# A change to a kernel

A Trainium2 kernel in raw Bass. Each change is traced through the code before it is run; then its result is given, and at the end why.

## The inputs

The reference program's inputs, by name, type and shape:

~~~text
L0_attn_x: float32 [4, 512, 256]
L0_attn_Wx: float32 [512, 256]
L0_attn_Wz: float32 [512, 256]
L0_attn_WB: float32 [8192, 256]
L0_attn_WC: float32 [8192, 256]
L0_attn_Wdt: float32 [64, 256]
L0_attn_Wlam: float32 [64, 256]
L0_attn_Wth: float32 [4096, 256]
L0_attn_A_log: float32 [64]
L0_attn_Bn_w: float32 [128]
L0_attn_Cn_w: float32 [128]
L0_attn_B_bias: float32 [64, 128]
L0_attn_C_bias: float32 [64, 128]
L0_attn_Wout: float32 [256, 512]
L0_ffn_Wr: float32 [64, 256]
L0_ffn_Wg: float32 [64, 256, 96]
L0_ffn_Wu: float32 [64, 256, 96]
L0_ffn_Wd: float32 [64, 96, 256]
~~~

## The kernel

This version passes the check below. Parts that the changes do not touch are left out, as marked.

~~~python
from contextlib import ExitStack
import numpy as np
import concourse.bass as bass
from concourse import mybir
F32 = mybir.dt.float32
F32R = mybir.dt.float32r
ALU = mybir.AluOpType
ACT = mybir.ActivationFunctionType
AX_X = mybir.AxisListType.X
P = 128
BATCH, SEQ, D = 4, 512, 256
SG = 2
# ... lines 13 to 20 left out
TT = SEQ // P
RT = SG * TT
NU = NT * SG
LAG = SG
NH, HP, NS = 64, 8, 128
NP = NH // 2
CL = 64
NC = SEQ // CL
DIN = NH * HP
KI = DIN // P
UN = 4
PW = 2 * HP
ROWW = 2 * SEQ + 32 * NC
BCW, THW = 4 * KD * P, KD * P
EPS_LN, EPS_NORM = 1e-5, 1e-6
MAGIC = 12582912.0
TWO_PI = 6.283185
class Signal:
    def __init__(self, every, ctx, nc, name, ahead=0, unit=1):
        self.sem, self.first, self.unit = ctx.enter_context(nc.semaphore(name)), 1 + ahead, unit
        every.append(self)
    def at(self, n):
        return n * self.unit + self.first
def split_matmul(e, dst, pairs, start, stop):
    n, c, ins = len(pairs) * 3, 0, None
    for (ah, al), (mh, ml) in pairs:
        for a, m in ((ah, mh), (al, mh), (ah, ml)):
            ins = e.matmul(dst, a, m, start=start and c == 0, stop=stop and c == n - 1,
# ... lines 49 to 51 left out
def build(nc, x_in, w_ffn, w_router, w_bc, w_th, w_x, w_z, w_dtl, w_dth, a_log, w_out, bias_in, norm_w_in,
          sel_ffn_in, ident_in, cst_in, out):
    with ExitStack() as ctx:
        signals = []
        def ev(name, ahead=0):
            return Signal(signals, ctx, nc, name, ahead)
# ... lines 58 to 61 left out
        bank = [ctx.enter_context(nc.psum_tensor(f"bank{i}", [P, SEQ], F32)) for i in range(8)]
        sb = sb_in(ctx)
# ... lines 64 to 67 left out
        std, rstd = sb("std", [P, TT]), sb("rstd", [P, TT])
        eps_ln, eps_nm, magic, half_pi = (sb(n, [P, 1]) for n in ("eps_ln", "eps_nm", "magic", "half_pi"))
# ... lines 70 to 73 left out
        CST = {}
        at_col = 0
        for n, w in (("shift_mask", SEQ), ("diag_mask", SEQ), ("last_row", 1), ("head_mask", 32 * (NC - 1)),
                     ("chunk_mask", P), ("row_sel", P), ("one_hot", P + 6)):
# ... lines 78 to 80 left out
        constant = lambda n: cst[:, CST[n][0]:CST[n][0] + CST[n][1]]
        row_sel = sb("row_sel", [P, P], F32R)
        one_hot = constant("one_hot")
        sel = sb("sel", [2 * GE, GT, P], F32R)
        with ExitStack() as ffn_ctx:
# ... lines 86 to 101 left out
            std1, rstd1 = sb("std1", [P, TT]), sb("rstd1", [P, TT])
        comb_dram = nc.dram_tensor("comb_dram", [NE, 2, SG, SEQ], F32R, kind="Internal").ap().bitcast(F32)
        attn_ctx = ctx
        sb = sb_in(attn_ctx)
        xbc = [sb(f"xbc{i}", [P, 4, SEQ]) for i in range(4)]
# ... lines 107 to 113 stand in the diff
        x1, x2 = sb("x1", [P, NH, TT, HP]), sb("x2", [P, NH, TT, HP])
# ... lines 115 to 121 stand in the diff
        dt_bc, al_bc = ([sb(f"{n}{i}", [P, SEQ]) for i in range(2)] for n in ("dt_bc", "al_bc"))
        end_bc = [sb(f"end_bc{i}", [P, 32 * NC]) for i in range(4)]
        rrow = sb("rrow", [P, 4, SEQ], F32R)
        wb_raw, th_raw = ([sb(f"{n}{i}", [P, w]) for i in range(2)] for n, w in (("wb_raw", BCW), ("th_raw", THW)))
# ... lines 126 to 131 left out
        bias = sb("bias", [P, NP, 4])
        norm_w = sb("norm_w", [P, 4])
        stdr = decay_t[0:8, :, :, :].rearrange("p k q a -> p (k q a)")
        rc_in, rc, rc_hi, rc_lo = sb("rc_in", [P, 32]), sb("rc", [P, 32]), sb("rc_hi", [P, 32], F32R), sb("rc_lo", [P, 32], F32R)
        dks = [xc[:, i, :] for i in range(2)]
        m1, m2 = sq[:, 0, :], sq[:, 1, :]
# ... lines 138 to 144 stand in the diff
        dect = rot[0][0:NH, 3, :]
        hrow = rot[1][0:NH, 0:3, :].rearrange("p a b -> p (a b)")[:, 0:ROWW]
        dtk = tmp[:, 0, :].rearrange("p (s t n) -> p s t n", s=2, t=TT)
        lamk = tmp[:, 1, :].rearrange("p (s t n) -> p s t n", s=2, t=TT)
        gam = tmp[:, 2, 0:TT * NH].rearrange("p (t n) -> p t n", t=TT)
        oml = tmp[:, 2, TT * NH:].rearrange("p (t n) -> p t n", t=TT)
        dlt = tmp[:, 3, 0:TT * NH].rearrange("p (t n) -> p t n", t=TT)
        coef = tmp[:, 3, TT * NH:].rearrange("p (t n) -> p t n", t=TT)
        silu_z = [sqt[:, 0, :], sqt[:, 1, :], sqs[:, 0, :], sqs[:, 1, :]]
        gated = rot[1]
        row_dram = nc.dram_tensor("row_dram", [NP, 2, ROWW], F32, kind="Internal").ap()
        rr_dram = [nc.dram_tensor(f"rr_dram{i}", [2, 8, SEQ], F32R, kind="Internal").ap().bitcast(F32) for i in range(2)]
# ... lines 157 to 159 left out
        e_init, e_phase = ev("e_init"), ev("e_phase")
        e_mean, e_xc, e_sq, e_var, e_std, e_rstd, e_xn, e_xh, e_xl = (
            ev(n) for n in "e_mean e_xc e_sq e_var e_std e_rstd e_xn e_xh e_xl".split())
        e_lg, e_sub, e_ex, e_chain, e_comb, e_ct, e_ch, e_cl = (
            ev(n) for n in "e_lg e_sub e_ex e_chain e_comb e_ct e_ch e_cl".split())
        e_hz = ev("e_hz")
        e_g, e_u, e_cb, e_down = ev("e_g"), ev("e_u"), ev("e_cb", 2 * GT), ev("e_down")
        e_silu, e_h1, e_h = ev("e_silu", 2), ev("e_h1", 2), ev("e_h", 2)
        e_hh, e_hl = ev("e_hh", LAG), ev("e_hl", LAG)
        e_wA, e_wP = ev("e_wA"), ev("e_wP")
        PHASES = 2 + SG
        e_xo = ev("e_xo")
# ... lines 172 to 179 left out
        e_rb = ev("e_rb")
        LN_TILES = [(xc, sq, xn, xh, xl, std, rstd, bank[2], bank[3]),
                    (xc1, sq1, xn1, xhs[1], xls[1], std1, rstd1, bank[4], bank[5])]
        def layernorm_pe(e, r, streams):
# ... lines 184 to 188 left out
            for r, x, xc, sq, xn, h, l, std, rstd, mb, vb in runs:
                e.wait_ge(e_sq.sem, e_sq.at(r + 1))
                for t in range(TT):
# ... lines 192 to 194 left out
            for r, x, xc, sq, xn, h, l, std, rstd, mb, vb in runs:
                e.wait_ge(e_rstd.sem, e_rstd.at(r + 1))
                for t in range(TT):
                    ins = e.matmul(mb[:, t * P:(t + 1) * P], rstd[:, t:t + 1].to_broadcast([P, P]), ident[:, :], start=True, stop=True)
                ins.then_inc(e_rb.sem, 1)
        def layernorm_dve(e, r, streams, between, f=None):
            runs = [(r + i, x) + LN_TILES[i] for i, x in enumerate(streams)]
            for r, x, xc, sq, xn, h, l, std, rstd, mb, vb in runs:
                e.wait_ge(e_mean.sem, e_mean.at(r + 1))
                for k in range(KD):
                    ins = e.tensor_tensor(xc[:, k, :], x(k), mb[:, :], ALU.subtract)
# ... lines 206 to 210 left out
            for r, x, xc, sq, xn, h, l, std, rstd, mb, vb in runs:
                e.wait_ge(e_rb.sem, e_rb.at(r + 1))
                for k in range(KD):
                    e.tensor_tensor(xn[:, k, 0:SEQ], xc[:, k, :], mb[:, :], ALU.mult).then_inc(e_xn.sem, 1)
            if f is None:
                return
            for s, (r, x, xc, sq, xn, h, l, std, rstd, mb, vb) in enumerate(runs):
                for k in range(KD):
                    e.wait_ge(e_xh.sem, e_xh.at(KD * (f * SG + s) + k + 1))
                    e.tensor_tensor(l[:, k, :], xn[:, k, 0:SEQ], h[:, k, :].bitcast(F32), ALU.subtract).then_inc(e_xl.sem, 1)
        def layernorm_act(e, r, streams, between, split=False):
            runs = [(r + i, x) + LN_TILES[i] for i, x in enumerate(streams)]
            for r, x, xc, sq, xn, h, l, std, rstd, mb, vb in runs:
                e.wait_ge(e_xc.sem, e_xc.at(r + 1))
                e.activation(sq[:, :, :], xc[:, :, :], ACT.Square).then_inc(e_sq.sem, 1)
            for r, x, xc, sq, xn, h, l, std, rstd, mb, vb in runs:
                e.wait_ge(e_var.sem, e_var.at(r + 1))
                e.activation(std[:, :], vb[:, 0:TT], ACT.Sqrt, bias=eps_ln[:, 0:1]).then_inc(e_std.sem, 1)
# ... lines 229 to 231 left out
            for r, x, xc, sq, xn, h, l, std, rstd, mb, vb in runs:
                for k in range(KD):
                    e.wait_ge(e_xn.sem, e_xn.at(KD * r + k + 1))
                    e.activation(h[:, k, :], xn[:, k, 0:SEQ], ACT.Copy).then_inc(e_xh.sem, 1)
        lgb, ctb = bank[0], [bank[1], bank[2]]
        def router_pe(e, s, r):
            e.wait_ge(e_xn.sem, e_xn.at(KD * (r + 1)))
            x = (xn, xn1)[s]
            for t in range(TT):
                for k in range(KD):
                    ins = e.matmul(lgb[:, (s * TT + t) * NE:(s * TT + t + 1) * NE], x[:, k, t * P:(t + 1) * P], wr_sb[:, k, :],
                                   start=k == 0, stop=k == KD - 1)
            ins.then_inc(e_lg.sem, 1)
        def comb_pe(e, f):
            e.wait_ge(e_comb.sem, e_comb.at(f + 1))
            e.nop(nofuse=True)
            for s in range(SG):
                for t in range(TT):
                    ins = e.transpose(ctb[s][0:NE, t * P:(t + 1) * P], comb[:, s * TT + t, :], ident[:, :])
            ins.then_inc(e_ct.sem, 1)
        CHAIN = 6
        def router_dve(e, f):
# ... lines 254 to 260 left out
            wide = lambda a: a[:, :].unsqueeze(2).to_broadcast([P, RT, NE])
            e.wait_ge(e_lg.sem, e_lg.at(SG * (f + 1)))
            step(e.tensor_reduce(lmax[:, :], logits, AX_X, ALU.max))
            e.tensor_tensor(lg[:, :, :], logits, wide(lmax), ALU.subtract).then_inc(e_sub.sem, 1)
# ... lines 265 to 272 left out
            step(e.scalar_tensor_tensor(wsel[:, :, :], rest[:, :, :], 0.0, ex[:, :, :], ALU.is_lt, ALU.mult))
            step(e.tensor_reduce(wsum[:, :], wsel[:, :, :], AX_X, ALU.add))
            step(e.reciprocal(wrec[:, :], wsum[:, :]))
            assert n[0] == CHAIN
            e.tensor_tensor(comb[:, :, :], wsel[:, :, :], wide(wrec), ALU.mult).then_inc(e_comb.sem, 1)
        def comb_dve(e, f):
            e.wait_ge(e_ch.sem, e_ch.at(f + 1))
            for s in range(SG):
                ins = e.tensor_tensor(comb_l[:, s, :], ctb[s][0:NE, :], comb_h[:, s, :].bitcast(F32), ALU.subtract)
# ... lines 282 to 316 left out
        def ffn_pe(e, f):
# ... lines 318 to 323 left out
            def group(g, G, it, first, last):
# ... lines 325 to 333 left out
                for i in range(GT):
                    if i == 0:
                        e.wait_ge(e_wP.sem, e_wP.at(GT * G + 2))
                    if i == 1:
                        e.wait_ge(e_wP.sem, e_wP.at(GT * G + 3))
                    start = first and g == 0 and i == 0
                    if start:
# ... lines 341 to 345 left out
                        for n in range(SG * KD):
                            e.matmul(bank[n][:, :], zero_w[:, :], xh[:, 0, :], start=True, stop=False, skip_group_check=True)
                        for s in range(SG):
                            down(2 * GT - 1, s)
                    for s in range(SG):
                        u = (G * GT + i) * SG + s
# ... lines 352 to 364 left out
        def ffn_start_act(e, f):
            e.wait_ge(a_wraw[0].sem, a_wraw[0].at(f * (NG // 2) + 1))
            for i in range(GT):
                e.activation(piece(w_hi[0], i), piece(w_raw[0], i), ACT.Copy).then_inc(e_wA.sem, 1)
        def ffn_act(e, f):
# ... lines 370 to 373 left out
            def group(g, G, it, first, last):
                for i in range(GT):
                    for s in range(SG):
                        u = (G * GT + i) * SG + s
# ... lines 378 to 386 left out
                        e.activation(h_hi[hslot(i, s)][:, :], hf[s][:, :], ACT.Copy).then_inc(e_hh.sem, 1)
                        if s or (last and g):
# ... lines 389 to 391 left out
                        if i < 2:
                            e.wait_ge(e_u.sem, e_u.at(SG * GT * G))
                        else:
                            e.wait_ge(e_down.sem, e_down.at(f * DOWNS + (it * 2 + g) * GT * SG + LAG))
                        e.activation(piece(w_hi[nx], i), piece(w_raw[nx], i), ACT.Copy).then_inc(e_wA.sem, 1)
            each_group(e, f, group)
        def ffn_pool(e, f):
            def lo(s, i):
                e.tensor_tensor(piece(w_lo[s], i), piece(w_raw[s], i), piece(w_hi[s], i).bitcast(F32), ALU.subtract).then_inc(e_wP.sem, 1)
# ... lines 401 to 403 left out
            def group(g, G, it, first, last):
                if not (last and g):
                    for i in range(GT):
                        e.wait_ge(e_wA.sem, e_wA.at(GT * (G + 1) + i + 1))
# ... lines 408 to 417 left out
        def ffn_dve(e, f):
            def group(g, G, it, first, last):
                for i in range(GT):
                    for s in range(SG):
                        u = (G * GT + i) * SG + s
                        e.wait_ge(e_silu.sem, e_silu.at(u + 1))
                        e.wait_ge(e_u.sem, e_u.at(u + 1))
                        e.tensor_tensor(h1[s][:, :], sg[s][:, :], up_bank[s][:, :], ALU.mult).then_inc(e_h1.sem, 1)
# ... lines 426 to 429 left out
                        e.tensor_tensor(hf[s][:, :], h1[s][:, :], gate_bank[s][:, :], ALU.mult).then_inc(e_h.sem, 1)
                        e.wait_ge(e_hh.sem, e_hh.at(u + 1))
                        e.tensor_tensor(h_lo[hslot(i, s)][:, :], hf[s][:, :],
                                                  h_hi[hslot(i, s)][:, :].bitcast(F32), ALU.subtract).then_inc(e_hl.sem, 1)
            each_group(e, f, group)
            e.wait_ge(e_down.sem, e_down.at((f + 1) * DOWNS))
            for s in range(SG):
                for m in range(KD):
                    ins = e.scalar_tensor_tensor(xs[:, s, m, :], acc(s, m)[:, :], 0.5, xs[:, s, m, :], ALU.mult, ALU.add)
# ... lines 439 to 442 left out
        def ffn_sp(e, f):
            def group(g, G, it, first, last):
                e.wait_ge(e_cb.sem, e_cb.at(SG * GT * (G - 1)))
# ... lines 446 to 448 left out
                if not last:
                    e.wait_ge(e_wP.sem, e_wP.at(GT * (G + 1)))
# ... lines 451 to 467 left out
        e_th, e_tu, e_cum = ev("e_th", 1), ev("e_tu"), ev("e_cum")
        e_rnd, e_nfr, e_afr, e_cs = ev("e_rnd"), ev("e_nfr"), ev("e_afr"), ev("e_cs")
        e_rB, e_rC, e_xb, e_xcc = ev("e_rB"), ev("e_rC", 2), ev("e_xb"), ev("e_xcc")
# ... lines 471 to 477 stand in the diff
        XBANK = [bank[0], bank[1]]
        SSB, YB = bank[2], bank[3]
        pair_w = lambda w, i, k: w[:, (i * KD + k) * P:(i * KD + k + 1) * P]
        xn_k = [xn[:, k, 0:SEQ] for k in range(KD)]
        y4 = lambda a: a.rearrange("p (k h d) -> p k h d", k=NC, h=2 * UN)
        xbanks = [bank[3], W[3], W[0], W[1]]
        def prep_pe(e, b, r):
# ... lines 485 to 489 left out
            for k in range(KD):
                ins = e.matmul(W[0][0:NH, :], wdth_sb[:, k, :], xn[:, k, 0:SEQ], start=k == 0, stop=k == KD - 1)
            for s in range(2):
                for t in range(TT):
                    for k in range(KD):
                        ins = e.matmul(W[1 + s][:, t * P:(t + 1) * P], xn[:, k, t * P + s:(t + 1) * P + s], wdtl_sb[:, k, :],
                                       start=k == 0, stop=k == KD - 1)
            ins.then_inc(e_p1.sem, 1)
# ... lines 498 to 508 stand in the diff
            for k in range(NC):
                ins = e.matmul(W[2][CL:P, k * CL:(k + 1) * CL], dect[:, k * CL:(k + 1) * CL], ident[0:NH, 0:NH],
                               start=True, stop=True)
            ins.then_inc(e_p5.sem, 1)
            A_pe(e, b * NP + 2, 2, b * (NP // 2) + 2)
        def prep_act(e, b):
            e.wait_ge(e_p1.sem, e_p1.at(b + 1))
            parts = ((sp_e[0:NH, 0, :], W[0][0:NH, :]), (tok(sp_e, 1), steps_of(0)), (tok(sp_e, 2), steps_of(1)))
# ... lines 517 to 524 left out
            e.activation(hm(sp_e), hm(sp_e), ACT.Exp, scale=-1.0)
            e.activation(tm(sp_e), tm(sp_e), ACT.Exp, scale=-1.0).then_inc(e_pc.sem, 1)
# ... lines 527 to 529 left out
            e.activation(neg_a[:, :], neg_a[:, :], ACT.Copy, scale=-1.0).then_inc(e_pc.sem, 1)
# ... lines 531 to 536 left out
            e.activation(alpha, dth, ACT.Exp, scale=neg_a[:, 0:1]).then_inc(e_pc.sem, 1)
# ... lines 538 to 540 left out
            src = W[2][CL:P, :].rearrange("p (k a q) -> p k q a", k=NC, a=2)
            e.activation(decay_t[CL:P, :, :, :], src, ACT.Copy).then_inc(e_p3.sem, 1)
        PREP_STEPS = 10
        e_pd, e_pu, e_p6 = ev("e_pd"), ev("e_pu"), ev("e_p6")
        sp_e, sp_u, sp_l = rot[1][:, 0:2, :], rot[1][:, 2:4, :], btr
        hm, tm = (lambda a: a[0:NH, 0, :]), (lambda a: a[:, 1, :])
        tok = lambda a, s: a[:, 1, (s - 1) * TT * NH:s * TT * NH].rearrange("p (t n) -> p t n", t=TT)
        steps_of = lambda s: W[1 + s][:, :].rearrange("p (t n) -> p t n", t=TT)[:, :, 0:NH]
        tail_of = lambda s: W[1 + s][:, :].rearrange("p (t n) -> p t n", t=TT)[:, :, NH:]
        def prep_dve(e, b):
            n = [0]
            def step(ins):
                ins.then_inc(e_pd.sem, 1)
# ... lines 554 to 560 stand in the diff
                ins = e.tensor_scalar(part(sp_u), part(sp_e), 1.0, None, ALU.add)
            ins.then_inc(e_pu.sem, 1)
            e.wait_ge(e_pu.sem, e_pu.at(b + 1))
# ... lines 564 to 569 stand in the diff
            step(ins)
            e.scalar_tensor_tensor(dth, W[0][0:NH, :], 0.0, sp_l[0:NH, 0, :], ALU.max, ALU.add).then_inc(e_p6.sem, 1)
# ... lines 572 to 577 stand in the diff
            step(e.tensor_tensor(alpha, alpha, alpha0, ALU.subtract))
            step(e.tensor_tensor_scan(dect, alpha0, alpha, 0.0, ALU.mult, ALU.add))
            e.tensor_copy(hrow[:, 0:SEQ], dth)
            e.tensor_copy(hrow[:, SEQ:2 * SEQ], alpha0)
            end_rows = hrow[:, 2 * SEQ:ROWW].rearrange("p (c k) -> p c k", k=NC)
# ... lines 583 to 588 stand in the diff
            step(e.tensor_tensor(coef, gam, dlt, ALU.add))
            assert n[0] == PREP_STEPS
            wide = lambda a, t: a[:, t, :].unsqueeze(2).to_broadcast([P, NH, HP])
            for t in range(TT):
                e.wait_ge(e_p2.sem, e_p2.at(TT * b + t + 1))
                src = xbanks[t][:, :].rearrange("p (n d) -> p n d", n=NH)
# ... lines 595 to 600 stand in the diff
                e.dma_start(th_raw[s][:, :], w_th[s]).then_inc(a_th[s].sem, 16)
                e.dma_start(wb_raw[s][:, :], w_bc[s]).then_inc(a_wb[s].sem, 16)
            for dst, src in ((wx_sb, w_x), (wdtl_sb, w_dtl), (wdth_sb, w_dth),
                             (bias, bias_in), (norm_w, norm_w_in), (neg_a, a_log)):
                e.dma_start(dst[:], src).then_inc(a_aw.sem, 16)
        def early_sp(e, b):
            for i in range(2):
                e.wait_ge(e_pj.sem, e_pj.at(4 * (b * NP + 1 + i)))
                e.nop(nofuse=True)
                e.dma_start(wb_raw[i][:, :], w_bc[2 + i]).then_inc(a_wb[i].sem, 16)
        def prep_sp(e, b):
            e.wait_ge(e_p4.sem, e_p4.at(b + 1))
            e.nop(nofuse=True)
            for a in range(2):
# ... lines 615 to 617 left out
                for kp in range(2):
                    dst = row_dram[:, kp, SEQ + a * (SEQ // 2):SEQ + (a + 1) * (SEQ // 2)]
                    s4 = hrow[r, SEQ:2 * SEQ].rearrange("p (t k c) -> p t k c", t=TT, k=2)
                    e.dma_start(dst.rearrange("q (t c) -> q t c", t=TT), s4[:, :, kp, :]).then_inc(a_roww.sem, 16)
# ... lines 622 to 627 left out
        def row_sp(e, dst, q, cols, sem):
            for a in range(2):
                src = row_dram[q] if isinstance(q, int) else row_dram[bass.ds(q, 1)].rearrange("a r w -> (a r) w")
                half = slice(CL * a, CL * a + CL)
                e.dma_start(dst[half, :], src[a:a + 1, cols].to_broadcast([CL, cols.stop - cols.start])).then_inc(sem, 16)
        def dt_sp(e, q, j):
            row_sp(e, dt_bc[j % 2], q, slice(0, SEQ), a_dt[j % 2].sem)
        def al_sp(e, q, j):
            row_sp(e, al_bc[j % 2], q, slice(SEQ, 2 * SEQ), a_al[j % 2].sem)
        def end_sp(e, q, j):
            row_sp(e, end_bc[j % 4], q, slice(2 * SEQ, ROWW), a_end[j % 4].sem)
        def T_pe(e, m, j, cnt):
            e.wait_ge(a_th[j % 2].sem, a_th[j % 2].at(cnt))
            e.wait_ge(e_bt.sem, e_bt.at(2 * (m - 2)))
            for k in range(KD):
                ins = e.matmul(W[2][:, :], pair_w(th_raw[j % 2], 0, k), xn_k[k], start=k == 0, stop=k == KD - 1)
            ins.then_inc(e_th.sem, 1)
# ... lines 645 to 663 stand in the diff
            e.activation(afr[:, :], nfr[:, :], ACT.Abs).then_inc(e_afr.sem, 1)
            e.activation(cs_sn[j % 2][:, 1, :], nfr[:, :], ACT.Sin, scale=-TWO_PI)
            e.wait_ge(e_afr.sem, e_afr.at(m + 1))
            e.activation(cs_sn[j % 2][:, 0, :], afr[:, :], ACT.Sin, scale=-TWO_PI, bias=half_pi[:, 0:1]).then_inc(e_cs.sem, 1)
        def A_pe(e, m, j, cnt, parts=range(4)):
# ... lines 669 to 675 stand in the diff
        def ss_pe(e, m, j):
            if j % 2 == 0:
                e.wait_ge(e_sr.sem, e_sr.at(m // 2 if isinstance(m, int) else m >> 1))
            for ty in range(2):
                e.wait_ge(e_sqs.sem, e_sqs.at(2 * m + ty + 1))
                c = (j % 2) * 2 + ty
                e.matmul(SSB[:, :], one_hot[:, 6 - 2 * c:6 - 2 * c + P], sqs[:, ty, :],
                         start=c == 0, stop=c == 3, skip_group_check=True).then_inc(e_ssm.sem, 1)
        def A_act(e, m, j, parts=range(4)):
            if parts[0] == 0:
                e.wait_ge(e_t.sem, e_t.at(2 * (m - 3)))
            for i in parts:
# ... lines 688 to 700 stand in the diff
            e.activation(stdr, SSB[0:8, :], ACT.Sqrt, scale=1.0 / NS, bias=eps_nm[0:8, 0:1]).then_inc(e_sr.sem, 1)
        def R_dve(e, gm):
# ... lines 703 to 713 stand in the diff
            e.wait_ge(e_rl.sem, e_rl.at(gm))
            e.nop(nofuse=True)
            e.dma_start(rc_in[:, :], stdr.rearrange("r (c w) -> r c w", w=32)).then_inc(a_r1.sem, 16)
            e.wait_ge(e_rl.sem, e_rl.at(gm + 1))
            e.nop(nofuse=True)
            for hl, src in ((0, rc_hi), (1, rc_lo)):
                dst = rr_dram[par][hl].rearrange("r (c w) -> (r c) w", w=32)
                e.dma_start(dst, src[:, :].bitcast(F32)).then_inc(a_r2.sem, 16)
            e.wait_ge(a_r2.sem, a_r2.at(2 * (gm + 1)))
            e.nop(nofuse=True)
            e.wait_ge(e_rC.sem, e_rC.at(2 * (gm - 1)))
# ... lines 725 to 728 left out
        def F_pe(e, n, j, cnt):
# ... lines 730 to 734 left out
            for ty, evt in ((0, e_rB), (1, e_rC)):
                e.matmul(W[ty][:, :], row_sel[r, :], rrow[r, (j % 2) * 2 + ty, :], start=True, stop=True).then_inc(evt.sem, 1)
        def F_dve1(e, n, j):
            e.wait_ge(e_X.sem, e_X.at(4 * (n + 1)))
            for ty, src, dst in ((0, e_rB, e_xb), (1, e_rC, e_xcc)):
                e.wait_ge(src.sem, src.at(n + 1))
                both = xbc[j][:, 2 * ty:2 * ty + 2, :]
                e.tensor_tensor(both, both, W[ty][:, :].unsqueeze(1).to_broadcast([P, 2, SEQ]), ALU.mult).then_inc(dst.sem, 1)
        def F_dve2(e, n, j, cnt):
# ... lines 744 to 746 left out
            e.tensor_tensor_scan(dk, constant("shift_mask"), al_bc[j % 2][:, :], 0.0, ALU.add, ALU.mult).then_inc(e_D.sem, 1)
# ... lines 748 to 750 left out
            dend = dk.rearrange("p (c w) -> p c w", w=CL)[:, :, CL - 1:CL].to_broadcast([P, 2 * TT, PW])
            e.scalar_tensor_tensor(xwp[p2][:, :].rearrange("p (c w) -> p c w", w=PW), dend, constant("last_row"),
                                             x1p[j][:, :].rearrange("p (c w) -> p c w", w=PW), ALU.add, ALU.mult).then_inc(e_xw.sem, 1)
        def F_dve3(e, n, j, q, types):
            if types[0] == 0:
# ... lines 756 to 760 left out
            for ty in types:
                bias_of = lambda i: bias[:, bass.ds(q, 1) if not isinstance(q, int) else slice(q, q + 1), i:i + 1].rearrange("p a c -> p (a c)")
                for o, i in ((R, 2 * ty), (tmp, 2 * ty + 1)):
                    ins = e.scalar_tensor_tensor(o[:, 2 * ty:2 * ty + 2, :], X[:, i, :].unsqueeze(1).to_broadcast([P, 2, SEQ]),
                                                 bias_of(i), cs_sn[j % 2][:, :, :], ALU.add, ALU.mult)
                ins.then_inc(e_t.sem, 1)
        def F_pool(e, n, j, types):
            R = rot[j % 2]
            for ty in types:
                e.wait_ge(e_t.sem, e_t.at(2 * n + ty + 1))
                e.tensor_tensor(R[:, 2 * ty, :], R[:, 2 * ty, :], tmp[:, 2 * ty + 1, :], ALU.subtract)
# ... lines 772 to 784 stand in the diff
            e.wait_ge(e_R.sem, e_R.at(p + 1))
            e.wait_ge(e_H.sem, e_H.at(p))
            e.nop(nofuse=True)
            for a in range(2):
                if a and with_F:
                    e.wait_ge(e_xb.sem, e_xb.at(p + 2))
                    e.nop(nofuse=True)
                dst, h = W[3 if a == 0 else 0], slice(CL * a, CL * a + CL)
                for k in range(NC):
                    o = dst[CL * (k % 2):CL * (k % 2) + CL, CL * (k // 2):CL * (k // 2) + CL]
                    for eo in range(2):
                        ins = e.matmul(o, R[h, eo, CL * k:CL * k + CL], R[h, 2 + eo, CL * k:CL * k + CL],
                                       start=eo == 0, stop=eo == 1)
            ins.then_inc(e_G.sem, 1)
            for eo in range(2):
# ... lines 800 to 806 stand in the diff
                ins.then_inc(e_bte.sem, 1)
        def K_act(e, p, j):
            for eo in range(2):
                e.wait_ge(e_bte.sem, e_bte.at(2 * p + eo + 1))
                e.wait_ge(e_S.sem, e_S.at(p))
                e.activation(btr[:, eo, :], W[1 + eo][:, :], ACT.Copy).then_inc(e_bt.sem, 1)
        def K_dve1(e, p, j):
# ... lines 814 to 817 left out
            for a in range(2):
                g, c = W[3 if a == 0 else 0][:, half], slice(a * SEQ // 2, (a + 1) * SEQ // 2)
                e.tensor_tensor(m1[:, c], g, dk[:, c], ALU.mult)
                ins = e.tensor_tensor(m2[:, c], g, constant("diag_mask")[:, c], ALU.mult)
            ins.then_inc(e_M.sem, 1)
        def K2_pe(e, p, j):
# ... lines 824 to 826 left out
            xw = xwp[j % 2][:, :].rearrange("p (a t w) -> p a t w", a=2, t=TT)
            S = W[3]
            for eo in range(2):
                for t in range(TT):
                    nk = 2 if t < TT - 1 else 1
                    o = S[:, eo * 128:(eo + 1) * 128].rearrange("p (a d k) -> p a k d", a=2, d=HP)[:, :, 2 * t + 1:2 * t + 1 + nk, :]
                    i = xw[:, :, t, :].rearrange("p a (k d) -> p a k d", k=2)[:, :, 0:nk, :]
                    ins = e.matmul(o, btr[:, eo, t * P:(t + 1) * P], i, start=True, stop=True)
            ins.then_inc(e_S.sem, 1)
        def K_dve2(e, p, j, cnt):
# ... lines 837 to 847 stand in the diff
            y = YB[:, :].rearrange("p (k w) -> p k w", k=NC)
            c4 = lambda a: a.rearrange("p (c k d) -> p c k d", k=2, d=HP)
            for a in range(2):
                for t in range(TT):
                    o = y[0:CL, 2 * t:2 * t + 2, PW * j + HP * a:PW * j + HP * a + HP]
                    for n, (m, x) in enumerate(((m1, x1p), (m2, x2p))):
                        e.matmul(o, m[:, (a * TT + t) * CL:(a * TT + t + 1) * CL], c4(x[j][:, :])[:, a * TT + t],
                                 start=n == 0, stop=n == 1)
        def Y2_pe(e, p, j):
            R, y, hist = rot[j % 2], YB[:, :].rearrange("p (k w) -> p k w", k=NC), st[:, :].rearrange("p (o w k) -> p o w k", o=2, k=NC)
            c16 = slice(PW * j, PW * j + PW)
            e.wait_ge(e_H.sem, e_H.at(p + 1))
            for k in range(NC):
# ... lines 861 to 863 left out
        def Y_dve(e, p, q4, n, nfr_done):
# ... lines 865 to 869 left out
            dec = dec.rearrange("p k q a -> p k (q a)").unsqueeze(3).to_broadcast([CL, NC, 2 * UN, HP])
            e.wait_ge(e_nfr.sem, e_nfr.at(nfr_done))
            e.tensor_tensor(y4(ytmp), y4(YB[CL:P, :]), dec, ALU.mult).then_inc(e_ym.sem, 1)
            e.wait_ge(e_ym.sem, e_ym.at(n + 1))
            for h in range(2):
                of = lambda a: a.rearrange("p (t h w) -> p t h w", t=TT, h=2)[:, :, h, :]
                ins = e.tensor_tensor(ysb[h * CL:(h + 1) * CL, :, cols], of(ytmp), of(YB[0:CL, :]), ALU.add)
            ins.then_inc(e_yev.sem, 1)
        e_ym = ev("e_ym")
        def in_turn(j, first, last):
            T = not (last and j == UN - 1)
            A = not last or j == 0
            SS = not last or j <= 1
            RG = j % 2 == 1 and not (last and j == 3)
            K = not (first and j == 0)
            return T, A, SS, RG, K
        def turn_pe(e, b, it, first, last):
            N, Q, NB = b * NP + it * UN, it * UN, NP // UN
            for j in range(UN):
                n, q, p, jp = N + j, Q + j, N + j - 1, (j - 1) % UN
                T, A, SS, RG, K = in_turn(j, first, last)
                ac = b * (NP // 2) + it * 2 + (j + 3) // 2 + 1
                Y = not (first and j < 2)
                if T:
# ... lines 894 to 896 left out
                if A:
# ... lines 898 to 901 left out
                if A:
                    A_pe(e, n + 3, j + 3, ac, [1])
                if SS:
                    ss_pe(e, n + 2, j)
                if last and j >= 2:
                    z_pe(e, b, j - 2)
                if K:
                    K1_pe(e, p, jp, True, T)
                if A:
# ... lines 911 to 913 left out
                if A:
                    A_pe(e, n + 3, j + 3, ac, [3])
        def turn_act(e, b, it, first, last):
            N, Q, NB = b * NP + it * UN, it * UN, NP // UN
            for j in range(UN):
                n, q, p, jp = N + j, Q + j, N + j - 1, (j - 1) % UN
                T, A, SS, RG, K = in_turn(j, first, last)
                gm = b * (NP // 2) + it * 2 + j // 2
# ... lines 922 to 927 stand in the diff
                if A:
                    A_act(e, n + 3, j + 3, [1])
                if K:
# ... lines 931 to 936 stand in the diff
                    A_act(e, n + 3, j + 3, [2, 3])
        def turn_pool(e, b, it, first, last):
            N, Q, NB = b * NP + it * UN, it * UN, NP // UN
            for j in range(UN):
# ... lines 941 to 953 stand in the diff
            for j in range(UN):
                n, q, p, jp = N + j, Q + j, N + j - 1, (j - 1) % UN
                T, A, SS, RG, K = in_turn(j, first, last)
# ... lines 957 to 962 stand in the diff
                    T_dve2(e, n + 1, j + 1)
                if j == 1 and not first:
                    Y_dve(e, n - 2, q - 1 - UN, b * NB + it - 1, n + 1 + T)
# ... lines 966 to 971 stand in the diff
                    F_dve3(e, n, j, q, [0])
                if RG:
                    R_dve(e, gm + 1)
                if K:
                    if last and j >= 2:
                        F_dve3(e, n, j, q, [1])
                    K_dve2(e, p, jp, b * NB + it + (j > 0))
                if not (last and j >= 2):
                    F_dve3(e, n, j, q, [1])
        def turn_sp(e, b, it, first, last):
            N, Q, NB = b * NP + it * UN, it * UN, NP // UN
            for j in range(UN):
                n, q, p, jp = N + j, Q + j, N + j - 1, (j - 1) % UN
                T, A, SS, RG, K = in_turn(j, first, last)
                gm = b * (NP // 2) + it * 2 + j // 2
                if not (last and j >= 2):
                    e.wait_ge(e_tu.sem, e_tu.at(n + 1))
                    e.nop(nofuse=True)
                    dt_sp(e, q + 2, j + 2)
                    e.wait_ge(e_H.sem, e_H.at(n - 1))
                    e.nop(nofuse=True)
                    end_sp(e, q + 2, j + 2)
                if not (last and j >= 1):
# ... lines 995 to 998 left out
                if not last:
                    e.wait_ge(e_pj.sem, e_pj.at(4 * (n + 3)))
# ... lines 1001 to 1003 left out
                if not (last and j >= 2):
# ... lines 1005 to 1007 left out
                if RG:
                    R_sp(e, gm + 1, (j // 2 + 1) % 2, b * NB + it + 1)
        def pairs_pe(e, b):
            N, NB, G = b * NP, NP // UN, b * (NP // 2)
            e.wait_ge(e_p3.sem, e_p3.at(2 * b + 2))
            e.wait_ge(e_x12.sem, e_x12.at(b + 1))
            T_pe(e, N, 0, G + 1)
            e.wait_ge(e_tu.sem, e_tu.at(N + 1))
            turn_pe(e, b, 0, True, False)
            with e.Fori(1, NB - 1) as it:
                turn_pe(e, b, it, False, False)
            turn_pe(e, b, NB - 1, False, True)
            p, j = N + NP - 1, UN - 1
            z_pe(e, b, 2)
# ... lines 1022 to 1025 left out
            z_pe(e, b, 3)
            Y1_pe(e, p, j, 0)
            Y2_pe(e, p, j)
        def pairs_act(e, b):
# ... lines 1030 to 1035 stand in the diff
            with e.Fori(1, NB - 1) as it:
                turn_act(e, b, it, False, False)
            turn_act(e, b, NB - 1, False, True)
            p, j = N + NP - 1, UN - 1
            K_act(e, p, j)
            z_act(e, b, 2)
# ... lines 1042 to 1058 stand in the diff
            turn_dve(e, b, 0, True, False)
            with e.Fori(1, NB - 1) as it:
                turn_dve(e, b, it, False, False)
            turn_dve(e, b, NB - 1, False, True)
            p, j = N + NP - 1, UN - 1
            K_dve1(e, p, j)
            K_dve2(e, p, j, (b + 1) * NB)
            Y_dve(e, p, NP - UN, b * NB + NB - 1, N + NP)
        def pairs_sp(e, b):
            N, NB, G = b * NP, NP // UN, b * (NP // 2)
            R_sp(e, G, 0, b * NB + 1)
            e.wait_ge(e_th.sem, e_th.at(N + 1))
# ... lines 1071 to 1076 left out
            e.wait_ge(e_t.sem, e_t.at(2 * (N + NP - 3)))
# ... lines 1078 to 1080 left out
        def z_pe(e, b, f):
# ... lines 1082 to 1084 left out
            for k in range(KD):
                ins = e.matmul(XBANK[f % 2][:, :], wz_sb[:, k, f * P:(f + 1) * P], xn[:, k, 0:SEQ], start=k == 0, stop=k == KD - 1)
            ins.then_inc(e_z.sem, 1)
        def z_act(e, b, f):
            e.wait_ge(e_ssm.sem, e_ssm.at(2 * (b + 1) * NP))
            e.wait_ge(e_z.sem, e_z.at(KI * b + f + 1))
            e.activation(silu_z[f], XBANK[f % 2][:, :], ACT.Silu).then_inc(e_sz.sem, 1)
        def tail_pe(e, b):
            e.wait_ge(e_sz.sem, e_sz.at(KI * (b + 1)))
            e.wait_ge(e_yev.sem, e_yev.at((b + 1) * (NP // UN)))
            for f in range(KI):
                for t in range(TT):
                    ins = e.transpose(bank[f][:, t * P:(t + 1) * P], ysb[:, t, f * P:(f + 1) * P], ident[:, :])
                ins.then_inc(e_yT.sem, 1)
            e.wait_ge(e_gt.sem, e_gt.at(KI * (b + 1)))
            for m in range(KD):
                for f in range(KI):
                    ins = e.matmul(bank[4 + m][:, :], wo_sb[:, f, m * P:(m + 1) * P], gated[:, f, :], start=f == 0, stop=f == KI - 1)
                ins.then_inc(e_o.sem, 1)
        def tail_dve(e, b, s):
            e.wait_ge(e_Y.sem, e_Y.at((b + 1) * NP))
            for f in range(KI):
                e.wait_ge(e_sz.sem, e_sz.at(KI * b + f + 1))
                e.wait_ge(e_yT.sem, e_yT.at(KI * b + f + 1))
                e.tensor_tensor(gated[:, f, :], silu_z[f], bank[f][:, :], ALU.mult).then_inc(e_gt.sem, 1)
            for m in range(KD):
                e.wait_ge(e_o.sem, e_o.at(KD * b + m + 1))
                e.tensor_tensor(stream(s)(m), stream(s)(m), bank[4 + m][:, :], ALU.add)
# ... lines 1113 to 1141 left out
        def _(e):
            start_signals(e, 1)
            e.wait_ge(a_const.sem, a_const.at(NCONST))
            e.activation(sel[:, :, :], sel_raw[:, :, :], ACT.Copy)
            e.activation(row_sel[:, :], constant("row_sel"), ACT.Copy).then_inc(e_init.sem, 1)
# ... lines 1147 to 1163 left out
        def _(e):
# ... lines 1165 to 1169 left out
            e.memset(magic[:, :], MAGIC)
            e.memset(half_pi[:, :], float(np.pi / 2))
# ... lines 1172 to 1235 left out
def arrays_of(a):
# ... lines 1237 to 1243 left out
        groups.append(np.concatenate([g, u, d], axis=1))
# ... lines 1245 to 1250 left out
    bias = np.concatenate([per_row(a["L0_attn_B_bias"]), per_row(a["L0_attn_C_bias"])], axis=2)
# ... lines 1252 to 1262 left out
    last = (p % CL == CL - 1).astype(np.float32)[:, None]
# ... lines 1264 to 1299 left out
~~~

## The check

Each version is built for the chip and then run in the instruction-level simulator with its race detector on. The run must end, and the outputs must be finite and agree with the reference within bounds. A version can fail by a data race, a semaphore race, a deadlock, NaN or inf, wrong values, a read of memory that it has not written, or a refusal by the build. The simulator fills memory that was never written with NaN and refuses most reads of bytes that still belong to an earlier tile. The race detector takes semaphore waits and drains, with what follows from them, as order. Queue order serves between TensorE's matmuls and transposes, except in the row-tile case below; on another engine it does not order a compute instruction's write after an earlier compute instruction's read, whatever the distance. It also counts as data races, when nothing orders them, two engines on one PSUM bank and 32-partition quadrant, reads included; two matmuls from different row tiles of one tiling mode into one bank and quadrant; and two Pool instructions in which different Q7 cores both read or both write the same 16 partitions, the cores being counted from each operand's start partition. A wait on an engine's compute instruction covers its earlier compute instructions. Most reads of SBUF or PSUM bytes last written under another tensor's name are refused, padding included.

## Change 1, to the kernel above

~~~diff
--- before.py
+++ after.py
@@ -107,7 +107,7 @@
         rot = [sb(f"rot{i}", [P, 4, SEQ]) for i in range(2)]
         tmp = sb("tmp", [P, 4, SEQ])
         cs_sn = [sb(f"cs_sn{i}", [P, 2, SEQ]) for i in range(2)]
-        ths, turns, nfr = (sb(n, [P, SEQ]) for n in ("ths", "turns", "nfr"))
+        ths, nfr = (sb(n, [P, SEQ]) for n in ("ths", "nfr"))
         sqt = sb("sqt", [P, 2, SEQ])
         sqs = sb("sqs", [P, 2, SEQ])
         btr = sb("btr", [P, 2, SEQ])
@@ -115,7 +115,7 @@
         x1p = [sb(f"x1p{i}", [P, P]) for i in range(4)]
         x2p = [sb(f"x2p{i}", [P, P]) for i in range(4)]
         xwp = [sb(f"xwp{i}", [P, P]) for i in range(2)]
-        st_in = sb("st_in", [P, 32 * NC])
+        st_in = bank[7][:, 256:512]
         st = sb("st", [P, 32 * NC])
         ysb = sb("ysb", [P, TT, DIN])
         decay_t = sb("decay_t", [P, NC, NP, 2])
@@ -138,7 +138,7 @@
         one, cum = sb("one", [P, 1]), sb("cum", [P, SEQ])
         ones = one[:, :].to_broadcast([P, SEQ])
         ytmp = cum[0:CL, :]
-        afr, rnd = ths, turns
+        afr = ths
         dth = rot[0][0:NH, 0, :]
         alpha = rot[0][0:NH, 1, :]
         alpha0 = rot[0][0:NH, 2, :]
@@ -471,7 +471,7 @@
         e_t, e_R, e_D, e_xw, e_xp = ev("e_t", 6), ev("e_R"), ev("e_D"), ev("e_xw"), ev("e_xp")
         e_G, e_M, e_bte, e_bt = ev("e_G"), ev("e_M", 1), ev("e_bte"), ev("e_bt", 4)
         e_S, e_sm, e_H, e_Y, e_yev = ev("e_S", 1), ev("e_sm"), ev("e_H", 2), ev("e_Y", 3), ev("e_yev")
-        e_pj, e_X, e_sqs, e_ssm, e_sr = ev("e_pj", 4), ev("e_X", 2), ev("e_sqs"), ev("e_ssm", 2), ev("e_sr")
+        e_pj, e_X, e_sqs, e_ssm, e_sr = ev("e_pj", 4), ev("e_X", 2), ev("e_sqs", 2), ev("e_ssm", 2), ev("e_sr")
         e_rl, e_p1, e_p2, e_p3, e_p4, e_p5, e_pc = (ev(n) for n in "e_rl e_p1 e_p2 e_p3 e_p4 e_p5 e_pc".split())
         e_z, e_sz, e_yT, e_gt, e_o = (ev(n) for n in "e_z e_sz e_yT e_gt e_o".split())
         W = [bank[4], bank[5], bank[6], bank[7]]
@@ -498,11 +498,11 @@
             A_pe(e, b * NP, 0, b * (NP // 2) + 1)
             inner(0)
             inner(1)
+            ss_pe(e, b * NP, 0)
             A_pe(e, b * NP + 1, 1, b * (NP // 2) + 1)
             e.wait_ge(e_pd.sem, e_pd.at(b * PREP_STEPS + 3))
             inner(2)
             inner(3)
-            ss_pe(e, b * NP, 0)
             ss_pe(e, b * NP + 1, 1)
             e.wait_ge(e_p4.sem, e_p4.at(b + 1))
             e.nop(nofuse=True)
@@ -554,7 +554,6 @@
                 n[0] += 1
                 e.wait_ge(e_pd.sem, e_pd.at(b * PREP_STEPS + n[0]))
             starts = lambda a: a.rearrange("p (k c) -> p k c", k=NC)[:, :, 0:1]
-            e.memset(st_in[:, :], 0.0)
             e.memset(one[:, :], 1.0)
             e.wait_ge(e_pc.sem, e_pc.at(6 * b + 2))
             for part in (hm, tm):
@@ -564,6 +563,7 @@
             for part in (hm, tm):
                 ins = e.scalar_tensor_tensor(part(sp_e), part(sp_u), 1.0, part(sp_e), ALU.subtract, ALU.subtract)
             step(ins)
+            A_dve(e, b * NP, [0])
             e.wait_ge(e_pc.sem, e_pc.at(6 * b + 5))
             for part in (hm, tm):
                 ins = e.tensor_tensor(part(sp_l), part(sp_l), part(sp_e), ALU.subtract)
@@ -572,6 +572,7 @@
             for s in range(2):
                 ins = e.scalar_tensor_tensor(dtk[:, s], steps_of(s), 0.0, tok(sp_l, s + 1), ALU.max, ALU.add)
             step(ins)
+            A_dve(e, b * NP, [1])
             e.wait_ge(e_pc.sem, e_pc.at(6 * b + 6))
             step(e.tensor_copy(alpha0, alpha))
             step(e.memset(starts(alpha0), 0.0))
@@ -583,6 +584,8 @@
             e.memset(end_rows[:, :, 0:1], 0.0)
             ends = dect.rearrange("p (k c) -> p k c", k=NC)[:, 0:NC - 1, CL - 1]
             e.tensor_copy(end_rows[:, :, 1:NC], ends.unsqueeze(1).to_broadcast([NH, 32, NC - 1])).then_inc(e_p4.sem, 1)
+            A_dve(e, b * NP + 1, [0])
+            A_dve(e, b * NP + 1, [1])
             e.tensor_tensor(gam, lamk[:, 0], dtk[:, 0], ALU.mult)
             step(e.tensor_scalar(oml, lamk[:, 1], -1.0, 1.0, ALU.mult, ALU.add))
             step(e.tensor_tensor(dlt, oml, dtk[:, 1], ALU.mult))
@@ -595,6 +598,8 @@
                 e.tensor_tensor(x1[:, :, t, :], src, wide(coef, t), ALU.mult)
                 ins = e.tensor_tensor(x2[:, :, t, :], src, wide(gam, t), ALU.mult)
             ins.then_inc(e_x12.sem, 1)
+            e.wait_ge(e_x12.sem, e_x12.at(b + 1))
+            e.memset(st_in, 0.0)
         e_x12 = ev("e_x12")
         def attn_load_sp(e, b):
             for s in range(2):
@@ -645,19 +650,19 @@
         def T_dve1(e, m, j, cnt):
             e.wait_ge(e_th.sem, e_th.at(m + 1))
             e.wait_ge(a_dt[j % 2].sem, a_dt[j % 2].at(2 * cnt))
+            e.scalar_tensor_tensor(W[2][:, :], W[2][:, :], float(1 / (2 * np.pi)), dt_bc[j % 2][:, :], ALU.mult, ALU.mult).then_inc(e_tu.sem, 1)
+            e.wait_ge(e_tu.sem, e_tu.at(m + 1))
             e.wait_ge(e_nfr.sem, e_nfr.at(m))
-            e.scalar_tensor_tensor(turns[:, :], W[2][:, :], float(1 / (2 * np.pi)), dt_bc[j % 2][:, :], ALU.mult, ALU.mult).then_inc(e_tu.sem, 1)
-            e.wait_ge(e_tu.sem, e_tu.at(m + 1))
-            e.tensor_tensor_scan(cum[:, :], ones, turns[:, :], 0.0, ALU.mult, ALU.add).then_inc(e_cum.sem, 1)
+            e.tensor_tensor_scan(cum[:, :], ones, W[2][:, :], 0.0, ALU.mult, ALU.add).then_inc(e_cum.sem, 1)
         def T_dve2(e, m, j):
             e.wait_ge(e_rnd.sem, e_rnd.at(m + 1))
             e.wait_ge(e_cs.sem, e_cs.at(m))
             e.wait_ge(e_cum.sem, e_cum.at(m + 1))
-            e.scalar_tensor_tensor(nfr[:, :], rnd[:, :], MAGIC, cum[:, :], ALU.subtract, ALU.subtract).then_inc(e_nfr.sem, 1)
+            e.scalar_tensor_tensor(nfr[:, :], W[2][:, :], MAGIC, cum[:, :], ALU.subtract, ALU.subtract).then_inc(e_nfr.sem, 1)
         def T_act2(e, m, j):
             e.wait_ge(e_cum.sem, e_cum.at(m + 1))
             e.wait_ge(e_nfr.sem, e_nfr.at(m))
-            e.activation(rnd[:, :], cum[:, :], ACT.Identity, bias=magic[:, 0:1]).then_inc(e_rnd.sem, 1)
+            e.activation(W[2][:, :], cum[:, :], ACT.Identity, bias=magic[:, 0:1]).then_inc(e_rnd.sem, 1)
         def T_act3(e, m, j):
             e.wait_ge(e_nfr.sem, e_nfr.at(m + 1))
             e.wait_ge(e_t.sem, e_t.at(2 * (m - 1)))
@@ -669,7 +674,10 @@
             if parts[0] == 0:
                 e.wait_ge(a_wb[j % 2].sem, a_wb[j % 2].at(cnt))
             for i in parts:
-                e.wait_ge(e_X.sem, e_X.at(4 * m + i - 1))
+                if i % 2 == 0:
+                    e.wait_ge(e_X.sem, e_X.at(4 * m + i - 1))
+                else:
+                    e.wait_ge(e_sqs.sem, e_sqs.at(2 * m + i // 2))
                 for k in range(KD):
                     ins = e.matmul(XBANK[i % 2][:, :], pair_w(wb_raw[j % 2], i, k), xn_k[k], start=k == 0, stop=k == KD - 1)
                 ins.then_inc(e_pj.sem, 1)
@@ -688,13 +696,15 @@
                 e.wait_ge(e_pj.sem, e_pj.at(4 * m + i + 1))
                 e.activation(xbc[j % 4][:, i, :], XBANK[i % 2][:, :], ACT.Copy, scale=norm_w[:, i:i + 1])
                 if i % 2 == 0:
-                    e.wait_ge(e_sqs.sem, e_sqs.at(2 * m + i // 2))
-                e.activation(sqt[:, i % 2, :], XBANK[i % 2][:, :], ACT.Square).then_inc(e_X.sem, 1)
-        def A_pool(e, m, types=range(2)):
+                    e.wait_ge(e_sqs.sem, e_sqs.at(2 * (m - 1) + i // 2 + 1))
+                    e.activation(sqt[:, i // 2, :], XBANK[0][:, :], ACT.Square).then_inc(e_X.sem, 1)
+                else:
+                    e.activation(XBANK[1][:, :], XBANK[1][:, :], ACT.Square).then_inc(e_X.sem, 1)
+        def A_dve(e, m, types):
             for ty in types:
                 e.wait_ge(e_X.sem, e_X.at(4 * m + 2 * ty + 2))
                 e.wait_ge(e_ssm.sem, e_ssm.at(2 * (m - 1) + ty + 1))
-                e.tensor_tensor(sqs[:, ty, :], sqt[:, 0, :], sqt[:, 1, :], ALU.add).then_inc(e_sqs.sem, 1)
+                e.tensor_tensor(sqs[:, ty, :], XBANK[1][:, :], sqt[:, ty, :], ALU.add).then_inc(e_sqs.sem, 1)
         def R_act(e, gm):
             e.wait_ge(e_ssm.sem, e_ssm.at(4 * (gm + 1)))
             e.wait_ge(a_r1.sem, a_r1.at(gm))
@@ -703,11 +713,13 @@
             e.wait_ge(a_r1.sem, a_r1.at(gm + 1))
             e.wait_ge(a_r2.sem, a_r2.at(2 * gm))
             e.reciprocal(rc[:, :], rc_in[:, :]).then_inc(e_rc.sem, 1)
-            e.wait_ge(e_rc.sem, e_rc.at(2 * gm + 1))
-            e.tensor_copy(rc_hi[:, :], rc[:, :]).then_inc(e_rc.sem, 1)
-            e.wait_ge(e_rc.sem, e_rc.at(2 * gm + 2))
+        def R_act2(e, gm):
+            e.wait_ge(e_rc.sem, e_rc.at(gm + 1))
+            e.activation(rc_hi[:, :], rc[:, :], ACT.Copy).then_inc(e_rh.sem, 1)
+        def R_pool(e, gm):
+            e.wait_ge(e_rh.sem, e_rh.at(gm + 1))
             e.tensor_tensor(rc_lo[:, :], rc[:, :], rc_hi[:, :].bitcast(F32), ALU.subtract).then_inc(e_rl.sem, 1)
-        e_rc = ev("e_rc")
+        e_rc, e_rh = ev("e_rc"), ev("e_rh")
         def R_sp(e, gm, par, cnt):
             e.wait_ge(e_sr.sem, e_sr.at(gm + 1))
             e.nop(nofuse=True)
@@ -772,13 +784,14 @@
                 ins = e.tensor_tensor(R[:, 2 * ty + 1, :], R[:, 2 * ty + 1, :], tmp[:, 2 * ty, :], ALU.add)
             if ty == 1:
                 ins.then_inc(e_R.sem, 1)
-        def XP_pool(e, n, j, q):
+        def XP_act(e, n, j, q):
             e.wait_ge(e_Y.sem, e_Y.at(n - 3))
-            mask = constant("chunk_mask").rearrange("p (c k d) -> p c k d", c=2 * TT, k=2)
             for dst, src in ((x1p, x1), (x2p, x2)):
                 v = src[:, bass.ds(2 * q, 2) if not isinstance(q, int) else slice(2 * q, 2 * q + 2), :, :]
-                v = v.rearrange("p a t d -> p (a t) d").unsqueeze(2).to_broadcast([P, 2 * TT, 2, HP])
-                ins = e.tensor_tensor(dst[j % 4][:, :].rearrange("p (c k d) -> p c k d", c=2 * TT, k=2), v, mask, ALU.mult)
+                for k in range(2):
+                    o = dst[j % 4][:, :].rearrange("p (c k d) -> p c k d", c=2 * TT, k=2)[:, :, k, :]
+                    in_chunk = constant("chunk_mask")[:, k * HP:k * HP + 1]
+                    ins = e.activation(o, v.rearrange("p a t d -> p (a t) d"), ACT.Copy, scale=in_chunk)
             ins.then_inc(e_xp.sem, 1)
         def K1_pe(e, p, j, with_F, with_T):
             R = rot[j % 2]
@@ -800,7 +813,7 @@
                 if with_F and eo == 0:
                     e.wait_ge(e_xcc.sem, e_xcc.at(p + 2))
                 if eo == 1:
-                    e.wait_ge(e_tu.sem, e_tu.at(p + 1 + with_F + with_T))
+                    e.wait_ge(e_nfr.sem, e_nfr.at(p + 1 + with_F + with_T))
                     e.nop(nofuse=True)
                 for t in range(TT):
                     ins = e.transpose(W[1 + eo][:, t * P:(t + 1) * P], R[:, eo, t * P:(t + 1) * P], ident[:, :])
@@ -837,11 +850,11 @@
             e.wait_ge(e_S.sem, e_S.at(p + 1))
             e.wait_ge(e_Y.sem, e_Y.at(p))
             v = lambda a: a.rearrange("p (c k) -> p c k", k=NC)[:, :, 1:NC]
-            e.tensor_tensor(v(st_in[:, :]), v(W[3][:, 0:256]),
+            e.tensor_tensor(v(st_in), v(W[3][:, 0:256]),
                                       constant("head_mask").rearrange("p (c k) -> p c k", k=NC - 1), ALU.mult).then_inc(e_sm.sem, 1)
             e.wait_ge(e_sm.sem, e_sm.at(p + 1))
             e.wait_ge(a_end[j % 4].sem, a_end[j % 4].at(2 * cnt))
-            e.tensor_tensor_scan(st[:, :], end_bc[j % 4][:, :], st_in[:, :], 0.0, ALU.mult, ALU.add).then_inc(e_H.sem, 1)
+            e.tensor_tensor_scan(st[:, :], end_bc[j % 4][:, :], st_in, 0.0, ALU.mult, ALU.add).then_inc(e_H.sem, 1)
         def Y1_pe(e, p, j, yev):
             if j == 0:
                 e.wait_ge(e_yev.sem, e_yev.at(yev))
@@ -922,6 +935,7 @@
                 if A:
                     A_act(e, n + 3, j + 3, [0])
                 if T:
+                    XP_act(e, n + 1, j + 1, q + 1)
                     T_act2(e, n + 1, j + 1)
                 if RG:
                     R_act(e, gm + 1)
@@ -931,6 +945,8 @@
                     K_act(e, p, jp)
                 if T:
                     T_act3(e, n + 1, j + 1)
+                if RG:
+                    R_act2(e, gm + 1)
                 if last and j >= 2:
                     z_act(e, b, j - 2)
                 if A:
@@ -941,13 +957,9 @@
                 n, q, p, jp = N + j, Q + j, N + j - 1, (j - 1) % UN
                 T, A, SS, RG, K = in_turn(j, first, last)
                 gm = b * (NP // 2) + it * 2 + j // 2
-                if A:
-                    A_pool(e, n + 3, [0])
-                if T:
-                    XP_pool(e, n + 1, j + 1, q + 1)
                 F_pool(e, n, j, [0])
-                if A:
-                    A_pool(e, n + 3, [1])
+                if RG:
+                    R_pool(e, gm + 1)
                 F_pool(e, n, j, [1])
         def turn_dve(e, b, it, first, last):
             N, Q, NB = b * NP + it * UN, it * UN, NP // UN
@@ -957,6 +969,8 @@
                 gm = b * (NP // 2) + it * 2 + j // 2
                 if T:
                     T_dve1(e, n + 1, j + 1, b * (NP // 2) + it * 2 + (j + 1) // 2 + 1)
+                if not (last and j >= 2):
+                    A_dve(e, n + 2, [1])
                 F_dve1(e, n, j)
                 F_dve2(e, n, j, b * (NP // 2) + it * 2 + j // 2 + 1)
                 if T:
@@ -966,6 +980,8 @@
                 early = last and j >= 1
                 if early:
                     F_dve3(e, n, j, q, [0])
+                if A:
+                    A_dve(e, n + 3, [0])
                 if K:
                     K_dve1(e, p, jp)
                 if not early:
@@ -1030,6 +1046,9 @@
             N, NB, G = b * NP, NP // UN, b * (NP // 2)
             R_act(e, G)
             A_act(e, N + 2, 2)
+            R_act2(e, G)
+            e.wait_ge(e_x12.sem, e_x12.at(b + 1))
+            XP_act(e, N, 0, 0)
             T_act2(e, N, 0)
             T_act3(e, N, 0)
             turn_act(e, b, 0, True, False)
@@ -1042,17 +1061,14 @@
             z_act(e, b, 3)
         def pairs_pool(e, b):
             N, NB, G = b * NP, NP // UN, b * (NP // 2)
-            A_pool(e, N)
-            A_pool(e, N + 1)
-            e.wait_ge(e_x12.sem, e_x12.at(b + 1))
-            XP_pool(e, N, 0, 0)
-            A_pool(e, N + 2)
+            R_pool(e, G)
             turn_pool(e, b, 0, True, False)
             with e.Fori(1, NB - 1) as it:
                 turn_pool(e, b, it, False, False)
             turn_pool(e, b, NB - 1, False, True)
         def pairs_dve(e, b):
             N, NB, G = b * NP, NP // UN, b * (NP // 2)
+            A_dve(e, N + 2, [0])
             R_dve(e, G)
             T_dve1(e, N, 0, G + 1)
             T_dve2(e, N, 0)
~~~

### Trace

1. Diff by hunk.
 - `turns` is dropped, `rnd` goes, and `afr` stays on `ths`.
 - `st_in` becomes `bank[7][:, 256:512]`, the upper half of W[3].
 - `e_sqs` gets ahead 2.
 - prep_pe: `ss_pe(e, b * NP, 0)` moves up, before the A_pe of pair 1.
 - prep_dve: the `st_in` memset moves to the end, and four `A_dve` calls are added.
 - T_dve1, T_act2, T_dve2: turns and rounded turns now live in W[2] (bank 6).
 - A_pe, A_act, A_dve: the odd square is formed in place in XBANK[1], and the sum moves from Pool to DVE.
 - R chain: rc_hi on ACT and rc_lo on Pool, with a new `e_rh`.
 - XP moves from Pool to ACT.
 - K1_pe waits `e_nfr` in place of `e_tu` before the eo=1 transposes.
 - turn_* and pairs_*: calls are placed to match.

2. Semaphore bases. For the `ev` signals `at(n)` is n plus 1 plus ahead, so ahead keeps negative arguments legal. The smallest new argument is `e_sqs.at(2 * (m - 1) + i // 2 + 1)` at m=0, i=0, which is -1; ahead 2 covers it. `e_rh.at(gm + 1)` starts at 1. Counts agree.

3. `st_in` in bank 7: does PE overwrite columns 256 to 511 after the memset? K1 writes W[3] at columns `CL * (k // 2)`, at most 3*64+63 = 255, and K2 uses `eo * 128` up to 255. The prep projection into W[3] is read for x1/x2 before `e_x12`, and the memset waits on that. `start=True` clears the written-bits of a bank, not its data, as the Trainium skill's PSUM page says. The k=0 columns therefore stay 0.

4. `st_in` order. The scan of pair p reads st_in and the product of pair p+1 writes it, both on DVE. K1_pe(p+1) waits `e_H.at(p + 1)`, then K2 raises `e_S`, on which K_dve2(p+1) waits; that chain orders the write after the read, and keeps PE off bank 7 during the scan. Each DVE instruction has one PSUM tensor input: `W[3]` with head_mask, then `st_in` with end_bc. Legal.

5. XBANK[1] in place. ACT reads it twice and squares it into itself in fp32. A_dve waits e_X 4m+2ty+2, and PE's next odd part waits `e_sqs.at(2 * m + i // 2)`, so DVE's read is finished. For i=2 the wait `e_X.at(4m+1)` covers ACT's read of bank 0. sqt half `i // 2` is rewritten only after the previous pair's sqs of that type. These orders hold.

6. Prep order. A_pe(N) part 3 waits for A_dve(N,[0]), which needs e_X of parts 0 and 1. A_pe(N+1) part 3 waits for A_dve(N+1,[0]), which DVE issues after `e_p4`, itself behind `e_pc` 6b+6. If ACT ran all of A_act(N+1) before raising that count, there would be a cycle. The A_act calls in prep_act are among left-out lines, so this remains undecided.

7. W[2] in the steady state. Lifetime of pair m: T_pe writes it, the DVE stt rewrites it (`e_tu`), the scan reads it (`e_cum`), ACT writes the rounded value (`e_rnd`), and the nfr stt reads it (`e_nfr`). Before the change only the first stt read W[2], so `e_tu` released the bank; now only `e_nfr` does. K1_pe in turn n has p = n-1 and waits `e_nfr.at(p + 1 + with_F + with_T)` = n+2 when T holds, so pair n+1 is finished. T_pe of the next turn comes after that on PE, and `e_bt.at(2 * (m - 2))` covers the btr copies of W[2]. Middle turns are in order. When T is false the count is n+1, which matches the last pair.

8. First turns, where K is false. For turn j=1, T_pe(N+2) must follow nfr of N+1, and no K1 ran in j=0. In j=0 `A_pe(e, n + 3, j + 3, ac, [3])` waits e_sqs 2(N+3)+1, given by A_dve(N+3,[0]). In turn_dve that call stands after `T_dve2(e, n + 1, j + 1)`. A wait on an engine's compute instruction covers its earlier compute instructions, so this turn is safe without K1.

9. Turn j=0: what holds T_pe(N+1) behind pair N's use of W[2]? pairs_pe still reads `T_pe(e, N, 0, G + 1)`, then `e.wait_ge(e_tu.sem, e_tu.at(N + 1))`, then turn_pe. T_pe's own waits are `a_th` and `e_bt.at(2 * (m - 2))`. With N=0, m=1 the argument is -2, which is 3 against a starting value of 5: already met. The weights for slot 1 were loaded early and do not depend on DVE.

10. Could an earlier PE wait cover it? A_pe(N+2) part 3 waits for A_dve(N+2,[0]), which pairs_dve issues before R_dve and T_dve1, so it covers nothing of T(N). ss_pe waits lie before T_pe(N). Lines 894 to 896 follow `if T:` at the top of the turn and are left out; the diff does not touch them, and under the earlier protocol `e_tu` was all that T_pe(N+1) needed. No printed line supplies an `e_nfr` or `e_cum` wait here.

11. Consequence. At `e_tu` of pair 0, PE may start `e.matmul(W[2][:, :], ...)` for pair 1, while DVE issues `tensor_tensor_scan(cum, ones, W[2], ...)`, with only `e_tu` and an already met `e_nfr.at(0)` before it. PE writes and DVE reads the same bytes of bank 6 with nothing between them. ACT's T_act2(N) then writes W[2] against PE too, and T_dve1(N+1) could take rounded values of pair 0 as input. The skill's PSUM page calls a TensorE write with a VectorE read on one bank and quadrant a collision.

12. Remaining places.
 - XP_act: `e_Y.at(n - 3)` frees x1p/x2p, and the mask column is a per-partition scale; pair N waits `e_x12`.
 - R chain: reciprocal (`e_rc`), ACT copy (`e_rh`), Pool subtract (`e_rl`). Before it rewrites rc, R_dve waits `a_r2.at(2 * gm)`, for DMAs issued after `e_rl`, so Pool's read is past. Pool touches SBUF only.
 - nfr: `e_cs.at(m)` still guards it.

13. Weighing. The W[2] overwrite in the first turn arises at once after prep, on every batch, and depends on no rare schedule: the wait that remains names the event before the bank's last three users. The prep cycle of step 6 would come earlier but rests on unseen lines. The forecast is a data race on bank 6 between T_pe of pair 1 and the scan of pair 0.

Verdict before the run: it fails with a data race (chance of passing: 8 in 100).

### Result

The version failed with a data race.

~~~text
PsumBankConflict: PSUM bank conflict (core 0): PE WRITE(bank6) and the earlier DVE READ(bank6) both use PSUM bank 6, partitions 0-31, and nothing orders them: the earlier instruction is DVE instruction #383 and engine PE is only synchronized with DVE instructions through #382.
Prior Instruction I-8542 : DVE TensorScalarPtr wait:S[e_nfr]>=R[DVE_tmp_8442] out=[dt.float32@cum_set:[[512, 128], [1, 512]]] in=[dt.float32@one_set:[[1, 128], [0, 512]], 0, dt.float32@bank6_set:[[512, 128], [1, 512]]] op0=AluOpType.mult reverse0=False op1=AluOpType.add reverse1=False apply_transpose=False is_tensor_scalar_addr=False is_scalar_tensor_tensor=True is_tensor_tensor_scan=True negate_second_output=False  update:S[e_cum]++1
Current Instruction I-1576 :  PE Matmult wait:S[e_bt]>=R[PE_tmp_1573] out=[dt.float32@bank6_set:[[512, 128], [1, 512]]] in=[dt.float32@xn_set:[[1028, 128], [1, 512]], dt.float32@th_raw1_set:[[256, 128], [1, 128]]] start_tensor_calc=True stop_tensor_calc=False tile_size=(128, 128) tile_position=(0, 0) 
~~~

## Trying a fix

Steps 9 to 11 found this. I-8542, DVE #383, is the scan of bank6 that raises `e_cum`; PE's I-1576 is synchronized only through #382. The surviving `e_tu` wait in `pairs_pe` must become `e_nfr`, covering the scan, ACT's rounding and the final DVE read.

~~~diff
--- before.py
+++ after.py
@@ -1029,5 +1029,5 @@
             e.wait_ge(e_x12.sem, e_x12.at(b + 1))
             T_pe(e, N, 0, G + 1)
-            e.wait_ge(e_tu.sem, e_tu.at(N + 1))
+            e.wait_ge(e_nfr.sem, e_nfr.at(N + 1))
             turn_pe(e, b, 0, True, False)
             with e.Fori(1, NB - 1) as it:
~~~

`e_nfr` for pair N follows the scan and, through `e_rnd`, the ACT write, so the next `T_pe` finds bank 6 free. A deadlock is unlikely: pair N needs `R_act2`, `XP_act` and `T_act2`, whose printed waits rest on preparation and `R_sp`, not on `turn_pe`. Later turns use the `e_nfr` wait in `K1_pe` or step 8's chain. The remaining risk is a hidden fault in the `st_in`, `XBANK[1]` or R-chain moves; passing is more likely. Chance of passing: 82 in 100.

The patched version passed the check.

The pass confirms the cure: `e_nfr` now holds the first turn behind the bank's last reader. It changes the target of one wait and gives up nothing of the change; no overlap on `W[2]` that it forbids was safe. The forecast says the printed waits "rest on preparation and `R_sp`"; `T_act2` also waits `e_cum`, which `T_dve1` raises after `T_pe(e, N, 0, G + 1)` and the `a_dt` load. Neither of these waits for `turn_pe` in the printed code, but the load's place in `prep_sp` is among left-out lines, so the absence of a deadlock rests on the passing run. The other hunks were not tested alone, and the patched version was not run on a chip.

## Why change 1 failed

The deciding rule, from the check and the Trainium skill's PSUM page, is that two engines must not use one bank and quadrant unordered. In the kernel before the change the scan read `turns` in SBUF, so `e_tu` did free the bank. On hardware the values could come out wrong (not run): that page reports collisions with wrong reads, and here the matmul also overwrites data still needed.

The trace in hindsight. Steps 9 to 11 decided it, and they hold. So do the counts that clear the other turns: K1_pe's `e_nfr` argument is n+2 with T and n+1 without, and A_dve(N+3,[0]) follows T_dve2 of pair N+1.

Step 6 left a possible prep cycle open because the A_act calls in prep_act are left out. The failing run got past prep to T_pe, and the patched version keeps those lines and ends, so no such deadlock occurs. Step 10 rested partly on the left-out lines after `if T:`; the message confirms that they do not order PE behind the scan. The other moves in steps 3 to 5 and 12 stand unchanged in the patched version.

To carry over. When an intermediate moves into a PSUM bank that was formerly free after its first read, check every wait that released that bank, including the one ahead of the loop's first turn, against the new last user.
